# Transformer layers: feed-forward, attention, Mamba scan and mixture of experts

A Trainium2 kernel in raw Bass, and a series of changes to it. Each change is traced through the code, then its result is given.

The kernel keeps the activations `X` in SBUF and runs the feed-forward block `ffn0`, then `attention`, then stages such as `mamba` and `experts` on the tiles `RB`, `FB` and `WE` opened after `early.close()`. Each engine is driven through a `Line`, whose call waits for tokens, issues one instruction and returns that engine's semaphore count; `Slots` hands out PSUM banks and buffers together with the tokens that free them. In `mamba`, `enter` projects and convolves a chunk, `steps_of` makes the step sizes and the `bc` rows, `states` scans 16 states for two channel blocks at a time, and `leave` projects back into `X`. `spread_b` and `bring_c` select one row pair of `bc` with a column of `HOT` and spread it over 128 partitions by a matmul. `weave` interleaves these generators by rate, so program order per engine follows from the rates, while order between engines comes from the tokens.

## The inputs

The reference program's inputs, by name, type and shape:

~~~text
L0_attn_x: float32 [1, 1024, 256]
L0_attn_Wq: float32 [256, 256]
L0_attn_bq: float32 [256]
L0_attn_Wk: float32 [256, 256]
L0_attn_bk: float32 [256]
L0_attn_Wv: float32 [256, 256]
L0_attn_bv: float32 [256]
L0_attn_Wo: float32 [256, 256]
L0_attn_bo: float32 [256]
L0_ffn_w1: float32 [1024, 256]
L0_ffn_b1: float32 [1024]
L0_ffn_w2: float32 [256, 1024]
L0_ffn_b2: float32 [256]
L1_attn_in_proj_weight: float32 [1024, 256]
L1_attn_conv1d_weight: float32 [512, 4]
L1_attn_x_proj_weight: float32 [160, 512]
L1_attn_dt_proj_weight: float32 [512, 128]
L1_attn_dt_proj_bias: float32 [512]
L1_attn_A_log: float32 [512, 16]
L1_attn_D: float32 [512]
L1_attn_out_proj_weight: float32 [256, 512]
L1_ffn_centroids: float32 [16, 256]
L1_ffn_gate_bias: float32 [16]
L1_ffn_wg_s: float32 [256, 256]
L1_ffn_wu_s: float32 [256, 256]
L1_ffn_wd_s: float32 [256, 256]
L1_ffn_wg: float32 [16, 256, 128]
L1_ffn_wu: float32 [16, 256, 128]
L1_ffn_wd: float32 [16, 128, 256]
~~~

## The kernel

This version passes the check below. Parts that the changes do not touch are left out, as marked.

~~~python
from contextlib import ExitStack
import numpy as np
import concourse.bass as bass
from concourse import mybir
F = mybir.dt.float32
R = mybir.dt.float32r
BF = mybir.dt.bfloat16
U32 = mybir.dt.uint32
ALU = mybir.AluOpType
ACT = mybir.ActivationFunctionType
AX = mybir.AxisListType.X
P = 128
S = 1024
D = 256
NT = S // P
CH = 512
NCH = S // CH
TC = CH // P
FF = 1024
NH = 16
DI = 512
DN = 16
NE = 16
EPS = 1e-5
NB = (2 * S + NE * (P - 1)) // P
WB = 4
CONST = {}
# ... lines 28 to 32 left out
NCONST = _at
WSTAGE = {"qkv": 1536, "o": 512, "in": 2048, "xp": 768, "dt": 512, "outw": 1024, "cen": 32, "sh": 1536}
class Line:
    def __init__(self, engine, sem):
        self.e, self.sem, self.n, self.waited = engine, sem, 0, {}
    def wait(self, *tokens):
        for t in tokens:
            if t is None:
                continue
            if isinstance(t, list):
                self.wait(*t)
                continue
            key, sem, v = t
            if self.waited.get(key, 0) < v:
                self.waited[key] = v
                self.e.wait_ge(sem, v)
    def __call__(self, fn, *tokens, inc=True):
        self.wait(*tokens)
        if not inc:
            fn(self.e)
            return None
        self.n += 1
        fn(self.e).then_inc(self.sem, 1)
        return (self.sem.name, self.sem, self.n)
    @property
    def last(self):
        return (self.sem.name, self.sem, self.n) if self.n else None
class Slots:
    def __init__(self, items):
        self.free = [(i, []) for i in items]
    def get(self):
        return self.free.pop(0)
    def put(self, item, *tokens):
        self.free.append((item, list(tokens)))
class Area:
    def __init__(self, t, n):
        self.t, self.n, self.at = t, n, 0
    def take(self, n):
        a = self.at
        self.at += n
        assert self.at <= self.n, (self.at, self.n)
        return self.t[:, a:a + n]
def build(nc, d):
    ctx = ExitStack()
    with ctx:
        def sb(name, shape, dt):
            return ctx.enter_context(nc.sbuf_tensor(name, shape, dt))
        nsem = [0]
        def sem(name):
            nsem[0] += 1
            return ctx.enter_context(nc.semaphore(name))
        PS = ctx.enter_context(nc.psum_tensor("PS", [P, 8, 512], F))
        X = sb("X", [P, NT, D], F)
        C = sb("C", [P, NCONST], F)
# ... lines 87 to 89 left out
        XN = sb("XN", [P, 2, 2, NCH, CH], R)
        HOT = sb("HOT", [P, 32], R)
        TRI = sb("TRI", [P, 2 * P], BF)
        SM = sb("SM", [P, 320], F)
        early = ExitStack()
        NRA, NFA = 22528, 17792
        RA = early.enter_context(nc.sbuf_tensor("RA", [P, NRA], R))
        FA = early.enter_context(nc.sbuf_tensor("FA", [P, NFA], F))
        GX = nc.dram_tensor("GX", [NB * P, D], F, kind="Internal").ap()
        GY = nc.dram_tensor("GY", [NB * P, D], F, kind="Internal").ap()
# ... lines 100 to 105 left out
        def cst(name):
            a, n = CONST[name]
            return C[:, a:a + n]
# ... lines 109 to 111 left out
            def __init__(self, name):
                self.sem, self.n = sem(name), 0
            def __call__(self, out, in_, *tokens):
                sp.wait(*tokens)
                self.n += 16
                nc.sync.dma_start(out, in_).then_inc(self.sem, 16)
                return (self.sem.name, self.sem, self.n)
        def everyone():
            return [x.last for x in lines]
        banks = Slots([PS[:, i, :] for i in range(8)])
        def mm(out, lhsT, rhs, start, stop, *tokens, inc=False, skip=False):
            return pe(lambda e: e.matmul(out, lhsT, rhs, start=start, stop=stop, skip_group_check=skip),
                      *tokens, inc=inc)
        def group(out, pairs, *tokens, start=True, stop=True, skip=False):
            t = None
            for i, (a, b) in enumerate(pairs):
                t = mm(out, a, b, start and i == 0, stop and i == len(pairs) - 1,
                       *(tokens if i == 0 else ()), inc=i == len(pairs) - 1, skip=skip)
            return t
        def three(a, b):
            return [(a[0], b[0]), (a[1], b[0]), (a[0], b[1])]
        def tr(out, in_, *tokens, inc=True):
            return pe(lambda e: e.matmul(out, in_, ident, start=True, stop=True, is_transpose=True),
                      *tokens, inc=inc)
        def split(hi, lo, src, *tokens, on=None):
            on = on or act
            if on is act:
                t1 = act(lambda e: e.activation(hi, src, ACT.Copy), *tokens)
            else:
                t1 = on(lambda e: e.tensor_copy(hi, src), *tokens)
            t2 = dve(lambda e: e.tensor_tensor(lo, src, hi.bitcast(F), ALU.subtract), t1, *tokens)
            return [t1, t2]
# ... lines 144 to 184 left out
        def norm(ch, tmps, st, t_in, t_xnfree, pair=False):
# ... lines 186 to 192 left out
            a = pool(lambda e: e.tensor_scalar(rs, mv[:, :, 1], EPS, None, ALU.add), tk)
            a = pool(lambda e: e.tensor_tensor(rs, rs, mhalf, ALU.pow), a, t_eps)
            if pair:
                bp, f0 = banks2.get()
# ... lines 197 to 217 left out
        def xn(k, ch, a=0, b=CH):
            return (XN[:, 0, k, ch, a:b], XN[:, 1, k, ch, a:b])
        def ffn0(t_in):
            bar = everyone()
            ra, fa = Area(RA, NRA), Area(FA, NFA)
            H = [ra.take(8 * CH).rearrange("p (f n) -> p f n", f=8) for _ in range(2)]
# ... lines 224 to 230 left out
            for ch in range(NCH):
# ... lines 232 to 234 left out
                xa = X[:, ch * TC:ch * TC + TC, :]
                t_b = pool(lambda e: e.tensor_tensor(xa, xa, b2h.unsqueeze(1).broadcast_to([P, TC, D]), ALU.add),
                           t_n, t_b2h)
                accs = [banks.get() for _ in range(TC)]
                t_h = []
                def down(f):
                    for i in range(TC):
                        acc, fr = accs[i]
                        t = group(acc[:, 0:D], [(Hh[:, f, i * P:i * P + P], W2Q[:, f, :]),
                                                (Hl[:, f, i * P:i * P + P], W2Q[:, f, :])],
                                  t_h[f], t_w2q, *(fr if f == 0 else ()), start=f == 0, stop=f == 7)
                        if f == 7:
                            accs[i] = (acc, t)
                    t_hfree[f] = t
# ... lines 249 to 268 left out
            return t_out
        def chain(*gens):
            for g_ in gens:
                yield from g_
        def weave(*gens):
            live_ = [[g_, n_, 0.0] for g_, n_ in gens]
            while live_:
                for x in list(live_):
                    x[2] += x[1]
                    while x[2] >= 1:
                        x[2] -= 1
                        if next(x[0], live_) is live_:
                            live_.remove(x)
                            break
        def stage_of():
            return [FA[:, NFA - 3072:NFA - 1536], FA[:, NFA - 1536:NFA]]
        wst = stage_of()
        ch_w = [Chan("s_wst0"), Chan("s_wst1")]
        def attention(t_in):
# ... lines 288 to 293 left out
            KT = ra.take(8 * S).rearrange("p (j n) -> p j n", j=8)
            QT = ra.take(8 * CH).rearrange("p (j n) -> p j n", j=8)
# ... lines 296 to 298 left out
            V = fa.take(8 * 512).rearrange("p (t n) -> p t n", t=8)
            PT = Slots([fa.take(CH) for _ in range(16)])
            LAG = 2
# ... lines 302 to 306 left out
            M = fa.take(16)
# ... lines 308 to 319 left out
            Qv = Qall.bitcast(F).rearrange("p (t h c) -> p (t h) c", t=TC, c=64)
            pads.append(pool(lambda e: e.memset(Qv[:, :, 32:48], 0.0)))
            zq = pool(lambda e: e.memset(QT.bitcast(F), 0.0))
            kv = kk.bitcast(F).rearrange("p (t h c) -> p (t h) c", t=2, c=64)
            pads.append(pool(lambda e: e.memset(kv[:, :, 32:34], -1.0)))
            pads.append(pool(lambda e: e.memset(kv[:, :, 34:48], 0.0)))
            vv = V.rearrange("p t (h c) -> p (t h) c", c=32)
            pads.append(pool(lambda e: e.memset(vv[:, :, 16:17], 1.0)))
            pads.append(pool(lambda e: e.memset(vv[:, :, 17:32], 0.0)))
            t_out = [None] * NT
            Q4 = Qall.rearrange("p (t h c) -> p t h c", t=TC, c=64)
# ... lines 331 to 345 left out
            def project(ch):
                qkv0, f0_ = sets.get()
                tmps = Slots([qkv0[1][:, 0:256], qkv0[1][:, 256:512], qkv0[2][:, 0:256], qkv0[2][:, 256:512]])
                tmps.free = [(x, list(f0_)) for x, _ in tmps.free]
                t_xn, t_n = norm(ch, tmps, sts_[ch], t_in, None, pair=True)
                sets.put(qkv0, *[f for _, f in tmps.free])
                xa = X[:, ch * TC:ch * TC + TC, :]
                bo = cst("bo").unsqueeze(1).broadcast_to([P, TC, D])
                t_b = pool(lambda e: e.tensor_tensor(xa, xa, bo, ALU.add), t_n, t_c)
                if ch:
                    z_ = pool(lambda e: e.memset(Qv[:, :, 32:34], 0.0), shared["qfree"])
                else:
                    z_ = pads
                t_q, late = [], []
                yield
                for i in range(TC):
                    t = ch * TC + i
                    A = [xn(k, ch, i * P, i * P + P) for k in range(2)]
# ... lines 364 to 376 left out
                    banks2.put(bk, r1, r2)
                    cs = cst("CC")[:, t * 16:t * 16 + 16].unsqueeze(1).broadcast_to([P, 32, 16])
                    q3 = qk.rearrange("p (h c) -> p h c", c=16)
                    o3 = t1b.rearrange("p (h c) -> p h c", c=16)
                    w3 = t2b.rearrange("p (h c) -> p h c", c=16)
                    se = cst("SS")[:, t * 16:t * 16 + 8].unsqueeze(1).broadcast_to([P, 32, 8])
                    so = cst("SS")[:, t * 16 + 8:t * 16 + 16].unsqueeze(1).broadcast_to([P, 32, 8])
                    a = pool(lambda e: e.tensor_tensor(o3, q3, cs, ALU.mult), r1, *fs)
                    b = dve(lambda e: e.tensor_tensor(w3[:, :, 0:8], q3[:, :, 8:16], se, ALU.mult), r1)
                    c = dve(lambda e: e.tensor_tensor(w3[:, :, 8:16], q3[:, :, 0:8], so, ALU.mult))
# ... lines 387 to 394 left out
                    e1 = act(lambda e: e.activation(Q3[:, :, 0:16], rq, ACT.Copy), z_, shared["qfree"])
                    g2 = act(lambda e: e.activation(K3[:, :, 16:32], rk, ACT.Copy))
                    e2 = act(lambda e: e.activation(Q3[:, :, 48:64], rq, ACT.Copy))
                    g3 = dve(lambda e: e.tensor_tensor(K3[:, :, 48:64], rk, K3[:, :, 0:16].bitcast(F), ALU.subtract), g1)
                    e3 = dve(lambda e: e.tensor_tensor(Q3[:, :, 16:32], rq, Q3[:, :, 0:16].bitcast(F), ALU.subtract), e1)
                    sets.put(st, e3, e2, g3, g2)
                    t_q.append([e1, e2, e3])
                    yield
                    late.append((t, i, ks, [g1, g2, g3]))
                    if i:
                        keys(*late.pop(0))
# ... lines 406 to 409 left out
            def turn(ch, g, toks, free):
                bk, fr = banks2.get()
                for b in range(2):
                    j = 2 * g + b
                    for i in range(TC):
                        p = tr(bk[:, b, i * P:i * P + P], Qall[:, i * 1024 + j * P:i * 1024 + j * P + P].bitcast(F),
                               toks, *fr, inc=b == 1 and i == TC - 1)
                q4 = QT[:, 4 * (g % 2):4 * (g % 2) + 4, :].rearrange("p (h b) n -> p h b n", b=2)
                tk = [dve(lambda e: e.tensor_copy(q4[0:64, :, 0, :], bk[0:64]), p, free),
                      act(lambda e: e.activation(q4[64:128, :, 1, :], bk[64:128], ACT.Copy), p, free)]
                banks2.put(bk, *tk)
                return tk, p
            def maxima(ch, g):
# ... lines 423 to 431 left out
                def score(out, i, hh, c0, c1, start, stop, *toks, inc=False):
                    return mm(out, QT[:, 4 * (g % 2) + hh, i * P:i * P + P], KT[:, 2 * g + hh // 2, c0:c1], start, stop,
                              *toks, inc=inc)
                for i in range(TC):
                    w = (ch * TC + i) * P
                    if i % 2 == 0:
                        bk, fr = banks2.get()
                        for u in range(2):
                            m = mm(bk[:, u, :], identb, maskS.unsqueeze(1).broadcast_to([P, 4, P]), True, False, t_c16, tq, kt_, *fr)
                            for s_ in range(4):
                                d0 = w + s_ // 2 * P
# ... lines 443 to 454 left out
                    for h0 in range(0, 4, per):
                        bk, fr = banks2.get()
                        if per == 1:
                            flat = bk.rearrange("p b n -> p (b n)")
                            score(flat[:, 0:512], i, h0, 0, 512, True, True, tq, kt_, *fr)
                            m = score(flat[:, 512:w], i, h0, 512, w, True, True, inc=True)
                            r = dve(lambda e: e.reduce_max(N3[:, i, h0:h0 + 1], flat[:, 0:w], AX), m, t_m)
                        else:
                            for u in range(per):
                                m = score(bk[:, u % 2, (u // 2) * w:(u // 2) * w + w], i, h0 + u, 0, w, True, True, tq, kt_,
                                          *fr, inc=u == per - 1)
                            src = bk[:, :, 0:hpb * w].rearrange("p b (h n) -> p b h n", h=hpb)
# ... lines 467 to 478 left out
            def heads(ch, g):
# ... lines 480 to 483 left out
                def pv(kt, slots):
                    c0 = max(0, (kt - ch * TC) * P)
                    for hh in range(4):
                        pt, te = slots[hh]
                        t = mm(acc[0][32 * hh:32 * hh + 32, c0:CH], V[:, kt, (4 * g + hh) * 32:(4 * g + hh) * 32 + 32],
                               pt[:, c0:CH], kt == 0, kt == nk - 1, te, *acc[1], inc=hh == 3)
                    for pt, te in slots:
                        PT.put(pt, t)
                    return t
                for kt in range(nk + LAG):
                    if kt < nk:
                        slots = []
                        c0 = max(0, (kt - ch * TC) * P)
                        for hh in range(4):
                            bk, fr = banksT.get()
                            pt, fp = PT.get()
                            t = mm(bk[:, c0:CH], KT[:, 2 * g + hh // 2, kt * P:kt * P + P], QT[:, 4 * (g % 2) + hh, c0:CH],
                                   True, True, tq2, *fr, inc=True)
                            te = act(lambda e: e.activation(pt[:, c0:], bk[:, c0:], ACT.Exp, scale=0.25), t, *fp)
                            banksT.put(bk, te)
                            if kt >= ch * TC:
                                dd = pt[:, c0:c0 + P]
                                te = pool(lambda e: e.affine_select(out=dd, in_=dd, compare_op=ALU.is_ge, fill=0.0, base=0,
                                                                    pattern=[[1, P]], channel_multiplier=-1), te)
                            slots.append((pt, te))
# ... lines 509 to 526 left out
                o4 = att[:, :, g * 64:g * 64 + 64].rearrange("p t (h c) -> p t h c", c=16)
                a = dve(lambda e: e.tensor_tensor(o4, b4[:, :, :, 0:16], r3.unsqueeze(3).broadcast_to([P, TC, 4, 16]),
                                                  ALU.mult), a, shared["att"])
                shared["rc"] = a
                banksT.put(bk, a)
            def output(ch):
# ... lines 533 to 539 left out
                AT = [XN[:, s_, :, ch, :] for s_ in range(2)]
# ... lines 541 to 543 left out
                for i in range(TC):
                    bk, fr = banksT.get()
                    A = [[a[:, k, i * P:i * P + P] for a in AT] for k in range(2)]
# ... lines 547 to 552 left out
                    yield
            weave((project(0), 1))
            weave((maxima(0, 0), 1))
            for g in range(3):
                weave((maxima(0, g + 1), 1), (heads(0, g), 1))
            weave((chain(heads(0, 3), output(0)), 1), (project(1), 0.6))
            weave((maxima(1, 0), 1))
            for g in range(3):
                weave((maxima(1, g + 1), 0.5), (heads(1, g), 1))
            weave((heads(1, 3), 1))
            weave((output(1), 1))
            return t_out
        nmoe = [0]
# ... lines 566 to 570 left out
        def experts(t_in):
# ... lines 572 to 578 left out
            WS = [[ra.take(768) for _ in range(2)] for _ in range(2)]
            H = Slots([[ra.take(CH) for _ in range(2)] for _ in range(3)])
            st_, cen = [fa.take(40) for _ in range(NCH)], fa.take(32)
            XT = fa.take(NT * D).rearrange("p (t n) -> p t n", t=NT)
# ... lines 583 to 606 left out
            for ch in range(NCH):
                for i in range(TC):
                    A = [xn(k, ch, i * P, i * P + P) for k in range(2)]
# ... lines 610 to 612 left out
            def t8(n):
                return small.take(NT * n).rearrange("p (t e) -> p t e", t=NT)
# ... lines 615 to 624 left out
            banks.put(bk, a)
            gb = cst("gb").unsqueeze(1).broadcast_to([P, NT, 16])
            b = dve(lambda e: e.tensor_tensor(bi, aff, gb, ALU.add), a)
            tops = [dve(lambda e: e.max(top[:, i, :], bi[:, i, :]), b) for i in range(NT)]
            ixs = [dve(lambda e: e.max_index(ix[:, i, :], top[:, i, :], bi[:, i, :]), tops[i]) for i in range(NT)]
            io = cst("iota")[:, 0:16].unsqueeze(1).broadcast_to([P, NT, 16])
            c1 = dve(lambda e: e.tensor_tensor(o1, io, ix[:, :, 0:1].broadcast_to([P, NT, 16]), ALU.is_equal), ixs)
            c2 = dve(lambda e: e.tensor_tensor(o2, io, ix[:, :, 1:2].broadcast_to([P, NT, 16]), ALU.is_equal), ixs)
            c = dve(lambda e: e.tensor_tensor(mb, o1, o2, ALU.add), c1, c2)
            bk, fr = banks.get()
# ... lines 635 to 640 left out
            def down(n, ch, hh, tt):
                for i in range(TC):
                    t = ch * TC + i
                    acc, f_ = accs[t // 2]
                    o = acc[:, (t % 2) * D:(t % 2) * D + D]
                    fin[t] = group(o, three([x[:, i * P:i * P + P] for x in hh], [x[:, 512:768] for x in WS[n]]), tt,
                                   *(f_ if n == 0 else ()), start=n == 0 and t % 2 == 0, stop=n == 1, skip=True)
                H.put(hh, fin[t])
            def gateup(n, ch):
                bg, fg = banks.get()
                bu, fu = banks.get()
                X2 = [xn(k, ch) for k in range(2)]
                w = WS[n]
                mg = group(bg, [q for k in range(2) for q in three([x[:, k * 256:k * 256 + P] for x in w], X2[k])],
                           t_ws[n], t_xns[ch], *fg)
                mu = group(bu, [q for k in range(2) for q in three([x[:, k * 256 + P:k * 256 + 2 * P] for x in w], X2[k])], *fu)
                s_, fs = bufs.get()
                t = act(lambda e: e.activation(s_, bg, ACT.Silu), mg, *fs)
                banks.put(bg, t)
                return n, ch, bu, mu, s_, t
            def middle(n, ch, bu, mu, s_, t):
                h, fh = bufs.get()
                t = dve(lambda e: e.scalar_tensor_tensor(h, s_, 0.1, bu, ALU.mult, ALU.mult), t, mu, *fh)
                banks.put(bu, t)
                bufs.put(s_, t)
                hh, fhh = H.get()
                tt = split(hh[0], hh[1], h, t, *fhh, on=dve)
                bufs.put(h, *tt)
                return n, ch, hh, tt
            cb, cf = bufs.get()
            g0 = gateup(0, 0)
            r = bk[:, 0:128].rearrange("p (t e) -> p t e", e=16)
# ... lines 673 to 680 left out
            c = dve(lambda e: e.tensor_scalar(base, base, float(P), None, ALU.mult), c)
            c = dve(lambda e: e.tensor_tensor(bi, r, base.unsqueeze(1).broadcast_to([P, NT, 16]), ALU.add), c)
            banks.put(bk, c)
            t_i = []
            for o, s_, ii in ((o1, s1, i1), (o2, s2, i2)):
                x = top_ = cmp_ if False else None
                a = dve(lambda e: e.tensor_tensor(cb[:, 0:128].rearrange("p (t e) -> p t e", e=16), bi, o, ALU.mult), c, *cf, *t_i[-1:])
                a = dve(lambda e: e.reduce_sum(s_, cb[:, 0:128].rearrange("p (t e) -> p t e", e=16), AX), a)
                t_i.append(dve(lambda e: e.tensor_copy(ii, s_), a))
            pool.wait(t_i, t_n, t_gx if u_ == 0 else None, t_gxfree[0])
            for t in range(NT):
                for ii in (i1, i2):
                    nc.gpsimd.indirect_dma_start(GX, bass.IndirectOffsetOnAxis(ap=ii[:, t:t + 1], axis=0), XT[:, t, :],
                                                 None).then_inc(s_scat, 16)
            t_sc = (s_scat.name, s_scat, 16 * 2 * NT * (u_ + 1))
            cmp0 = cb[0:1, 0:NB * 16].rearrange("p (b e) -> p b e", e=16)
            a = dve(lambda e: e.tensor_tensor(cmp0, cst("iota")[0:1, 0:NB].unsqueeze(2).broadcast_to([1, NB, 16]),
                                              endb[0:1, :].unsqueeze(1).broadcast_to([1, NB, 16]), ALU.is_ge), ce, t_i)
            a = dve(lambda e: e.reduce_sum(es[0:1, 0:NB], cmp0, AX), a)
            bufs.put(cb, a)
            t_e = dve(lambda e: e.tensor_scalar(eid[0:1, 0:NB], es[0:1, 0:NB], float(NE - 1), 768.0, ALU.min, ALU.mult), a)
            a1 = dve(lambda e: e.tensor_tensor(o1, o1, aff, ALU.mult), t_i)
# ... lines 703 to 711 left out
            m0 = middle(*g0)
            g2 = gateup(1, 0)
            m1 = middle(*g1)
            down(*m0)
            g3 = gateup(1, 1)
            m2 = middle(*g2)
            down(*m1)
            m3 = middle(*g3)
# ... lines 720 to 733 left out
            def fetch(gi):
                a, b = groups[gi]
                x_, f_ = xin.get()
                t = ch_g[gi % 2](x_.rearrange("p (b n) -> p b n", n=D)[:, 0:b - a, :], gx3[:, a:b, :], t_sc, *f_)
                return x_, t
# ... lines 739 to 758 left out
            def stage2(pi, xt, t):
# ... lines 760 to 762 left out
                for u in range(a, b):
# ... lines 764 to 766 left out
                    for k in range(2):
                        m = mm(bk[:, (u - a) * D:(u - a) * D + D], xt[:, (u - a) * D + k * P:(u - a) * D + k * P + P],
                               WE[:, bass.ds(v + k * 256, 256)], k == 0, k == 1, t, t_we, *fr, inc=u == b - 1 and k == 1)
                xts.put(xt, m)
# ... lines 771 to 781 left out
            def stage3(pi, regs, h_, q):
                a, b = pairs[pi]
                bk, fr = banks.get()
                for u in range(b - a):
                    p = tr(bk[:, u * P:u * P + P], h_[:, u * P:u * P + P], q, *fr, inc=u == b - a - 1)
                hb.put(h_, p)
                ht, fh = hts.get()
                w = (b - a) * P
                t = dve(lambda e: e.tensor_copy(ht[:, 0:w], bk[:, 0:w]), p, *fh)
                banks.put(bk, t)
                return regs, ht, t
            def stage4(pi, regs, ht, t):
                a, b = pairs[pi]
                bk, fr = banks.get()
                for u in range(a, b):
                    v = regs[u - a]
                    m = mm(bk[:, (u - a) * D:(u - a) * D + D], ht[:, (u - a) * P:(u - a) * P + P],
                           WE[:, bass.ds(v + 512, 256)], True, True, t, *fr, inc=u == b - 1)
                hts.put(ht, m)
                gi = a // WB
# ... lines 802 to 828 left out
            t_gxfree[0] = [gs[-1][1], gs[-2][1]]
            pool.wait(t_st)
            t_out = [None] * NT
            for t in range(NT):
                ys_ = []
                for ii in (i1, i2):
                    y_, f_ = yg.get()
                    pool.wait(*f_)
                    nc.gpsimd.indirect_dma_start(y_, None, GY, bass.IndirectOffsetOnAxis(ap=ii[:, t:t + 1], axis=0))\
                        .then_inc(s_gath[t], 16)
# ... lines 839 to 849 left out
        def mamba(t_in):
# ... lines 851 to 854 left out
            def wsplit(name, n, i):
                out = [ra.take(n) for _ in range(2)]
                tk = []
                for a in range(0, n, 1536):
                    b = min(n, a + 1536)
                    t = ch_w[i % 2](wst[i % 2][:, 0:b - a], d[name][:, a:b], bar, wst_free[i % 2])
                    tt = split(out[0][:, a:b], out[1][:, a:b], wst[i % 2][:, 0:b - a], t, on=dve)
                    wst_free[i % 2] = tt
                    tk += tt
                    i += 1
                return out, tk, i
# ... lines 866 to 872 left out
            DT = [ra.take(CH) for _ in range(2)]
# ... lines 874 to 898 left out
            xns = [norm(ch, tmps, sts[ch], t_in, None)[0] for ch in range(NCH)]
            got, free = {}, {"xr": None, "xc2": None, "dt": None}
            def enter(ch):
                xr = xrs[ch]
                if ch:
                    t_z = dve(lambda e: e.tensor_copy(xr[:, :, 0:3], xrs[0][:, :, 512:515]), free["xr"])
                else:
                    t_z = dve(lambda e: e.memset(xr[:, :, 0:3], 0.0))
                tr_, tc_, tz_, tx_ = [], [], [], []
                for m in range(8):
                    bk, fr = banks.get()
                    g = group(bk, [q for k in range(2) for q in three([w[:, k, m * P:m * P + P] for w in W3], xn(k, ch))],
                              xns[ch], t_wi, *fr)
                    if m < 4:
                        a = act(lambda e: e.activation(xr[:, m, 3:515], bk, ACT.Copy), g, t_z)
                        tx_.append(a)
                        free["xr"] = list(tx_)
                    else:
                        a = act(lambda e: e.activation(sz[ch][:, m - 4, :], bk, ACT.Silu), g)
                        tz_.append(a)
                    banks.put(bk, a)
                    yield
                for w in range(4):
                    for m in range(4):
                        v = xc[ch][:, m, :]
                        c_ = cw[:, 4 * m + w:4 * m + w + 1]
                        if w == 0:
                            tc_.append(dve(lambda e: e.tensor_scalar(v, xr[:, m, 0:512], c_, None, ALU.mult), tx_[m], t_z))
                        else:
                            tc_[m] = dve(lambda e: e.scalar_tensor_tensor(v, xr[:, m, w:w + 512], c_, v, ALU.mult, ALU.add), tc_[m])
                    yield
                got["x", ch] = [act(lambda e, v=xc[ch][:, m, :]: e.activation(v, v, ACT.Silu), tc_[m]) for m in range(4)]
                got["z", ch] = tz_
                yield
            def steps_of(ch):
                t_xc = []
                for m in range(4):
                    v = xc[ch][:, m, :]
                    t_xc.append(split(XC2[0][:, m, :], XC2[1][:, m, :], v, got["x", ch][m], free["xc2"], on=dve))
                    yield
                bd, fd = banks.get()
                g1 = group(bd, [q for k in range(4) for q in three([w[:, k, 0:P] for w in X3], [x[:, k, :] for x in XC2])],
                           t_xc, t_wx, *fd)
                t_dd = split(DT[0], DT[1], bd, g1, free["dt"])
                banks.put(bd, *t_dd)
                yield
                bb, fb = banks.get()
                g2 = group(bb[0:64, :], [q for k in range(4) for q in three([w[:, k, P:P + 64] for w in X3],
                                                                            [x[:, k, :] for x in XC2])], *fb)
                free["xc2"] = g2
                bc = BCs[ch]
                a = act(lambda e: e.activation(bc[0:64, :], bb[0:64, :], ACT.Copy), g2)
                t_bb = dve(lambda e: e.tensor_tensor(bc[32:64, :], bb[32:64, :], bc[32:64, :].bitcast(F), ALU.subtract), a)
                banks.put(bb, t_bb)
                got["b", ch] = t_bb
                yield
                dd = []
                for m in range(4):
                    bk, fr = banks.get()
                    g = group(bk, three([w[:, m, :] for w in D3], DT), t_dd, t_wd, *fr)
                    b = cst("dtb")[:, m:m + 1]
                    v, u = dl[ch][:, m, :], uu[ch][:, m, :]
                    a = act(lambda e: e.activation(v, bk, ACT.Abs, bias=b), g)
                    r = act(lambda e: e.activation(u, bk, ACT.Relu, bias=b), g)
                    banks.put(bk, a, r)
                    dd.append((v, u, a, r))
                    yield
                free["dt"] = g
                ee = [act(lambda e, v=v: e.activation(v, v, ACT.Exp, scale=-1.0), a) for v, u, a, r in dd]
                yield
                ll = [act(lambda e, v=v: e.activation(v, v, ACT.Ln, bias=1.0), x) for (v, u, a, r), x in zip(dd, ee)]
                yield
                t_dl, t_u = [], []
                for m in range(4):
                    v, u, _, r = dd[m]
                    a = dve(lambda e: e.tensor_tensor(v, v, u, ALU.add), ll[m], r)
                    t_dl.append(a)
                    t_u.append(dve(lambda e: e.tensor_tensor(u, v, xc[ch][:, m, :], ALU.mult), a, got["x", ch][m]))
                    yield
                got["dl", ch], got["u", ch] = t_dl, t_u
            def states(ch, m0):
                t_bb, t_dl, t_u = got["b", ch], got["dl", ch], got["u", ch]
                bc = BCs[ch]
                cb, cfree = cbs.get()
                live = {}
                pend = []
                ys = {m: yb2.get() for m in (m0, m0 + 1)}
                gy = {}
                def spread_b(n):
                    bb, f_ = bbs.get()
                    return bb, mm(bb, HOT[0:64, n:n + 1].broadcast_to([64, P]), bc[0:64, :], True, True, t_bb, t_hot,
                                  *f_, inc=True)
                def store_b(bb, g):
                    s_, f_ = bs.get()
                    t = act(lambda e: e.activation(s_, bb, ACT.Copy), g, *f_)
                    bbs.put(bb, t)
                    return s_, t
                def bring_c(n):
                    return mm(cb, HOT[0:64, 16 + n:17 + n].broadcast_to([64, P]), bc[0:64, :], True, True,
                              *live.get("c", cfree), inc=True)
                def close():
                    n, m, h_, t3 = pend.pop(0)
                    c_, fc_ = shc.get()
                    t4 = dve(lambda e: e.tensor_tensor(c_, h_, cb, ALU.mult), t3, tc[n], *fc_)
                    sh.put(h_, t4, live.get("s"))
                    live["c"] = [t4]
                    if m > m0 and n + 1 < DN:
                        tc[n + 1] = bring_c(n + 1)
                    yb, fy = ys[m]
                    gy[m] = mm(yb, ident, c_, n == 0, n == DN - 1, t4, *(fy if n == 0 else ()), inc=True)
                    shc.put(c_, gy[m])
                nb = store_b(*spread_b(0))
                tc = {0: bring_c(0)}
                for n in range(DN):
                    Bs, t_B = nb
                    for m in (m0, m0 + 1):
                        if m == m0 and n + 1 < DN:
                            gb = spread_b(n + 1)
                        k = 16 * m + n
                        a_, fa_ = ab.get()
                        t1 = act(lambda e: e.activation(a_, dl[ch][:, m, :], ACT.Exp, scale=An[:, k:k + 1]), t_dl[m], t_an, *fa_)
                        b_, fb_ = sbb.get()
                        t2 = pool(lambda e: e.tensor_tensor(b_, uu[ch][:, m, :], Bs, ALU.mult), t_u[m], t_B, *fb_)
                        h_, fh_ = sh.get()
                        init = state[:, k:k + 1] if ch else 0.0
                        t3 = dve(lambda e: e.tensor_tensor_scan(h_, a_, b_, init, ALU.mult, ALU.add), t1, t2, t_st, *fh_)
                        ab.put(a_, t3)
                        sbb.put(b_, t3)
                        if len(pend) == 2:
                            close()
                        if m > m0 and n + 1 < DN:
                            nb = store_b(*gb)
                        if ch + 1 < NCH:
                            live["s"] = dve(lambda e: e.tensor_copy(state[:, k:k + 1], h_[:, CH - 1:CH]), t3)
                        pend.append((n, m, h_, t3))
                        yield
                    bs.put(Bs, t2)
                while pend:
                    close()
                got["s"] = live.get("s")
                cbs.put(cb, *live["c"])
                for m in (m0, m0 + 1):
                    yb, _ = ys[m]
                    u = uu[ch][:, m, :]
                    a = dve(lambda e: e.scalar_tensor_tensor(u, xc[ch][:, m, :], cst("Dp")[:, m:m + 1], yb, ALU.mult, ALU.add),
                            gy[m])
                    yb2.put(yb, a)
                    a = dve(lambda e: e.tensor_tensor(u, u, sz[ch][:, m, :], ALU.mult), a, got["z", ch][m])
                    got["ys", ch].append(split(XC2[0][:, m, :], XC2[1][:, m, :], u, a, free["xc2"], on=dve))
                    yield
            def leave(ch):
                for i in range(TC):
                    bk, fr = banks.get()
                    g = group(bk[:, 0:D], [q for k in range(4) for q in three([x[:, k, i * P:i * P + P] for x in XC2],
                                                                              [w[:, k, :] for w in P3])], got["ys", ch], t_wp, *fr)
                    xt = X[:, ch * TC + i, :]
                    a = dve(lambda e: e.tensor_tensor(xt, bk[:, 0:D], xt, ALU.add), g)
                    banks.put(bk, a)
                    t_out[ch * TC + i] = a
                    yield
                free["xc2"] = g
            got["ys", 0], got["ys", 1] = [], []
            weave((chain(enter(0), steps_of(0)), 1), (chain(range(8), enter(1)), 1))
            yb2, ab, cbs, bbs = Slots([]), Slots([]), Slots([]), Slots([])
            for s_, n_ in ((yb2, 2), (ab, 2), (cbs, 1), (bbs, 1)):
                s_.free = [banks.get() for _ in range(n_)]
            weave((chain(states(0, 0), states(0, 2)), 1), (steps_of(1), 1))
            t_st = got["s"]
            weave((chain(states(1, 0), states(1, 2)), 1), (leave(0), 0.5))
            got["we"] = [Chan(f"s_wf{i}")(WE[:, i * 4096:i * 4096 + 4096], d["wr"][:, i * 4096:i * 4096 + 4096], got["ys", 0])
                         for i in range(3)]
            for s_ in (yb2, ab, cbs, bbs):
                for b_, f_ in s_.free:
                    banks.put(b_, *f_)
            for _ in leave(1):
                pass
            t_we.extend(got["we"])
            return t_out
        class Pairs:
            def get(self):
                if not self.own:
                    raise AssertionError
                return self.own.pop(0)
            def put(self, bk, *tokens):
                self.own.append((bk, list(tokens)))
        banks2 = Pairs()
        banksT = Slots([])
        def lend():
            frs = {}
            got = [banks.get() for _ in range(8)]
            for b, f in got:
                frs[b.offset] = (b, f)
            order = sorted(frs)
            lst = [frs[o] for o in order]
            banks2.own = [(PS[:, 2 * i:2 * i + 2, :], lst[2 * i][1] + lst[2 * i + 1][1]) for i in range(2)]
            banksT.free = lst[4:7]
            banks.put(lst[7][0], *lst[7][1])
        def unlend():
            for bk, f in banks2.own:
                banks.put(bk[:, 0, :], *f)
                banks.put(bk[:, 1, :], *f)
            banks2.own = []
            for b, f in banksT.free:
                banks.put(b, *f)
        zt = FA[:, 14000:14000 + D]
        t_zero = pool(lambda e: e.memset(zt, 0.0))
        t_gx = Chan("s_gz")(GX.rearrange("(b p) d -> p b d", p=P), zt.unsqueeze(1).broadcast_to([P, NB, D]), t_zero, t_w2q)
        t = ffn0(t_x)
        for ln in lines:
            ln.wait(t_gx)
        lend()
        t = attention(t)
        unlend()
        early.close()
        NRA, NFA = 10240, 17088
        WE = sb("WE", [P, NE * 768], F)
        RA = sb("RB", [P, NRA], R)
        FA = sb("FB", [P, NFA], F)
# ... lines 1117 to 1127 left out
def layout(i):
    f = np.float32
    x = np.asarray(i["L0_attn_x"])[0]
    def kt(w, k):
        return np.ascontiguousarray(w.reshape(k, P, -1).transpose(1, 0, 2))
# ... lines 1133 to 1140 left out
    CC = np.concatenate([cos, cos], axis=1).reshape(NT, P, 16).transpose(1, 0, 2).reshape(P, NT * 16)
    SS = np.concatenate([-sin, sin], axis=1).reshape(NT, P, 16).transpose(1, 0, 2).reshape(P, NT * 16)
# ... lines 1143 to 1146 left out
    def rows(v):
        return np.broadcast_to(np.asarray(v)[None, :], (P, len(v)))
    def cols(v, k):
        return np.asarray(v).reshape(k, P, -1).transpose(1, 0, 2).reshape(P, -1)
# ... lines 1151 to 1181 left out
def kernel(**inputs):
# ... lines 1183 to 1187 left out
    for k, v in arrays.items():
        d[k[3:]] = nc.dram_tensor(k, v.shape, mybir.dt.from_np(v.dtype), kind="ExternalInput").ap()
    d["out"] = nc.dram_tensor("out", (P, NT, D), F, kind="ExternalOutput").ap()
# ... lines 1191 to 1195 left out
~~~

## The check

Each version is built for the chip and then run in the instruction-level simulator with its race detector on. The run must end, and the outputs must be finite and agree with the reference within bounds. A version can fail by a data race (a PSUM bank conflict among them), a semaphore race, a deadlock, NaN or inf, wrong values, a read of memory that it has not written, or a refusal by the build. The simulator fills memory that was never written with NaN and refuses most reads of bytes that still belong to an earlier tile.

## Change 1, to the kernel above

This one passes the check and is taken as given; some later changes start from it.

~~~diff
--- before.py
+++ after.py
@@ -947,10 +947,11 @@
                                                                             [x[:, k, :] for x in XC2])], *fb)
                 free["xc2"] = g2
                 bc = BCs[ch]
+                z = dve(lambda e: e.memset(bc[64:128, :].bitcast(F), 0.0), g2)
                 a = act(lambda e: e.activation(bc[0:64, :], bb[0:64, :], ACT.Copy), g2)
                 t_bb = dve(lambda e: e.tensor_tensor(bc[32:64, :], bb[32:64, :], bc[32:64, :].bitcast(F), ALU.subtract), a)
                 banks.put(bb, t_bb)
-                got["b", ch] = t_bb
+                got["b", ch] = [t_bb, z]
                 yield
                 dd = []
                 for m in range(4):
@@ -986,7 +987,7 @@
                 gy = {}
                 def spread_b(n):
                     bb, f_ = bbs.get()
-                    return bb, mm(bb, HOT[0:64, n:n + 1].broadcast_to([64, P]), bc[0:64, :], True, True, t_bb, t_hot,
+                    return bb, mm(bb, HOT[:, n:n + 1].broadcast_to([P, P]), bc, True, True, t_bb, t_hot,
                                   *f_, inc=True)
                 def store_b(bb, g):
                     s_, f_ = bs.get()
@@ -1062,9 +1063,9 @@
             yb2, ab, cbs, bbs = Slots([]), Slots([]), Slots([]), Slots([])
             for s_, n_ in ((yb2, 2), (ab, 2), (cbs, 1), (bbs, 1)):
                 s_.free = [banks.get() for _ in range(n_)]
-            weave((chain(states(0, 0), states(0, 2)), 1), (steps_of(1), 1))
+            weave((chain(states(0, 0), states(0, 2)), 1), (steps_of(1), 0.4))
             t_st = got["s"]
-            weave((chain(states(1, 0), states(1, 2)), 1), (leave(0), 0.5))
+            weave((chain(states(1, 0), states(1, 2)), 1), (leave(0), 0.2))
             got["we"] = [Chan(f"s_wf{i}")(WE[:, i * 4096:i * 4096 + 4096], d["wr"][:, i * 4096:i * 4096 + 4096], got["ys", 0])
                          for i in range(3)]
             for s_ in (yb2, ab, cbs, bbs):
~~~

## Change 2, on top of change 1

This one passes the check and is taken as given; some later changes start from it.

~~~diff
--- before.py
+++ after.py
@@ -995,7 +995,7 @@
                     bbs.put(bb, t)
                     return s_, t
                 def bring_c(n):
-                    return mm(cb, HOT[0:64, 16 + n:17 + n].broadcast_to([64, P]), bc[0:64, :], True, True,
+                    return mm(cb, HOT[:, 16 + n:17 + n].broadcast_to([P, P]), bc, True, True,
                               *live.get("c", cfree), inc=True)
                 def close():
                     n, m, h_, t3 = pend.pop(0)
~~~

## Change 3, on top of change 2

~~~diff
--- before.py
+++ after.py
@@ -1063,9 +1063,9 @@
             yb2, ab, cbs, bbs = Slots([]), Slots([]), Slots([]), Slots([])
             for s_, n_ in ((yb2, 2), (ab, 2), (cbs, 1), (bbs, 1)):
                 s_.free = [banks.get() for _ in range(n_)]
-            weave((chain(states(0, 0), states(0, 2)), 1), (steps_of(1), 0.4))
+            weave((chain(states(0, 0), states(0, 2)), 1), (steps_of(1), 1))
             t_st = got["s"]
-            weave((chain(states(1, 0), states(1, 2)), 1), (leave(0), 0.2))
+            weave((chain(states(1, 0), states(1, 2)), 1), (leave(0), 0.3))
             got["we"] = [Chan(f"s_wf{i}")(WE[:, i * 4096:i * 4096 + 4096], d["wr"][:, i * 4096:i * 4096 + 4096], got["ys", 0])
                          for i in range(3)]
             for s_ in (yb2, ab, cbs, bbs):
~~~

The change raises the `weave` rate of `steps_of(1)` from 0.4 to 1 and that of `leave(0)` from 0.2 to 0.3. Two things are to be checked: whether `leave(0)` issues its last read of `XC2` and sets `free["xc2"]` before `states(1, 0)` writes `XC2`, and whether `steps_of(1)` finds a free entry in `banks` at each `get` while `states` holds six.

`leave(0)` yields four times, once per `i`, and sets `free["xc2"] = g` on its fifth `next`. At rate 0.3 the fourth call, with the last read of `XC2`, falls in pass 14 (0.3 × 14 = 4.2), and the fifth in pass 17 (5.1). `states(1, 0)` yields 32 times in its `n`, `m` loops, so its first `split` into `XC2` comes in pass 33. That `split` takes the `g` of `leave(0)`; matmuls complete in program order, so `g` covers all four groups.

`banks` starts with eight entries, and `s_.free = [banks.get() for _ in range(n_)]` removes 2 + 2 + 1 + 1 = 6. `steps_of(1)` gets `bd`, `bb` and four times `bk`, and puts each back before the `yield` of the same step. For PSUM banks `states` draws on `yb2`, `ab`, `cbs` and `bbs` alone, so every `get` finds two entries.

At rate 1, `free["xc2"] = g2` is set in pass 6, ahead of the `split` of `states(0, 0)` in pass 33.

Verdict: it passes the check.

Result: the version passed the check.

## Change 4, on top of change 2

~~~diff
--- before.py
+++ after.py
@@ -947,7 +947,7 @@
                                                                             [x[:, k, :] for x in XC2])], *fb)
                 free["xc2"] = g2
                 bc = BCs[ch]
-                z = dve(lambda e: e.memset(bc[64:128, :].bitcast(F), 0.0), g2)
+                z = pool(lambda e: e.memset(bc[64:128, :].bitcast(F), 0.0), g2)
                 a = act(lambda e: e.activation(bc[0:64, :], bb[0:64, :], ACT.Copy), g2)
                 t_bb = dve(lambda e: e.tensor_tensor(bc[32:64, :], bb[32:64, :], bc[32:64, :].bitcast(F), ALU.subtract), a)
                 banks.put(bb, t_bb)
@@ -1063,9 +1063,9 @@
             yb2, ab, cbs, bbs = Slots([]), Slots([]), Slots([]), Slots([])
             for s_, n_ in ((yb2, 2), (ab, 2), (cbs, 1), (bbs, 1)):
                 s_.free = [banks.get() for _ in range(n_)]
-            weave((chain(states(0, 0), states(0, 2)), 1), (steps_of(1), 0.4))
+            weave((chain(states(0, 0), states(0, 2)), 1), (steps_of(1), 1))
             t_st = got["s"]
-            weave((chain(states(1, 0), states(1, 2)), 1), (leave(0), 0.2))
+            weave((chain(states(1, 0), states(1, 2)), 1), (leave(0), 0.3))
             got["we"] = [Chan(f"s_wf{i}")(WE[:, i * 4096:i * 4096 + 4096], d["wr"][:, i * 4096:i * 4096 + 4096], got["ys", 0])
                          for i in range(3)]
             for s_ in (yb2, ab, cbs, bbs):
~~~

The change moves the memset of `bc[64:128, :]` from the vector engine to Pool and raises the `weave` rates of `steps_of(1)` and `leave(0)` to 1 and 0.3. Two things are to be checked: whether `spread_b` and `bring_c` read `bc` only after the Pool token `z` is waited for, and whether `leave(0)` finishes reading `XC2` before `states(1, 0)` overwrites it.

`got["b", ch] = [t_bb, z]` reaches the `mm` in `spread_b`, where `Line.wait` turns it into a wait on the vector semaphore and one on Pool's. `bring_c(0)` follows on the same `Line`, so both read `bc` after `z`. `leave(0)` at rate 0.3 issues its last `XC2` read in pass 14 and sets `free["xc2"]` in pass 17; `states(1, 0)` writes `XC2` in pass 33.

Pool's own order decides. `steps_of(1)` at rate 1 issues its memset in pass 6, between the `t2` for `n` = 2, second `m`, and the `t2` for `n` = 3, first `m`. The memset starts at partition 64, so Q7 core 0 writes partitions 64 to 79; the 128-partition `t2` has core 4 write them.

That `t2` waits for a `t_u` of chunk 0, for `t_B`, which rests on `spread_b(3)` from pass 5 under `got["b", 0]`, and for a `t3` already issued. All precede chunk 1's `z`. Nothing makes Pool wait for the memset, so the two writes race.

Verdict: it fails with a data race.

Result: the version failed with a data race.

~~~text
RaceCondition: Serialization hazard (Pool instruction with Q7 core 0 writing SBUF partitions 64-79 then Pool instruction with Q7 core 4 writing SBUF partitions 64-79): the earlier instruction is Pool instruction #217 and engine Pool is only synchronized with Pool instructions through #216 when the current instruction issues; two Q7 cores both reading, or both writing, the same 16 SBUF partitions at the same time can corrupt data and hang the Pool engine (seen on trn2 hardware). Make the Pool engine wait for the earlier instruction's completion before it issues the current one.
Earlier instruction:
I-6568 :  PL Memset wait:S[s_pe]>=744 out=[dt.float32@XN_set+262656:[[4096, 64], [1, 512]]] mode=Const constant=0  update:S[s_pool]++1
Current instruction:
[cut]
~~~

## Change 5, on top of change 1

~~~diff
--- before.py
+++ after.py
@@ -951,7 +951,7 @@
                 a = act(lambda e: e.activation(bc[0:64, :], bb[0:64, :], ACT.Copy), g2)
                 t_bb = dve(lambda e: e.tensor_tensor(bc[32:64, :], bb[32:64, :], bc[32:64, :].bitcast(F), ALU.subtract), a)
                 banks.put(bb, t_bb)
-                got["b", ch] = [t_bb, z]
+                got["b", ch] = t_bb
                 yield
                 dd = []
                 for m in range(4):
@@ -987,7 +987,7 @@
                 gy = {}
                 def spread_b(n):
                     bb, f_ = bbs.get()
-                    return bb, mm(bb, HOT[:, n:n + 1].broadcast_to([P, P]), bc, True, True, t_bb, t_hot,
+                    return bb, mm(bb, HOT[0:64, n:n + 1].broadcast_to([64, P]), bc[0:64, :], True, True, t_bb, t_hot,
                                   *f_, inc=True)
                 def store_b(bb, g):
                     s_, f_ = bs.get()
~~~

The change returns `spread_b` to 64 partitions and `got["b", ch]` to `t_bb` alone, keeping the vector-engine memset of `bc[64:128, :]` and the `weave` rates 0.4 and 0.2. Two things are to be checked: whether every remaining reader of `bc` stays within partitions 0 to 63, and whether `steps_of(1)` and `leave(0)` issue their `XC2` reads before `states` refills it.

`spread_b` again reads `bc[0:64, :]`, and `bring_c` in the version it starts from reads `bc[0:64, :]` too. The memset's rows 64 to 127 meet neither matmul. Dropping `z` from the list also removes no wait: `z` and `t_bb` are counts on one semaphore, and `z` is issued first on `dve`. `Line.wait` on `[t_bb, z]` waits for the larger count and then skips the smaller through `self.waited.get(key, 0) < v`. With `t_bb` alone the emitted wait is identical, and it still covers the memset.

`steps_of(1)` issues its last `XC2` read and sets `free["xc2"] = g2` on its sixth `next`. At rate 0.4 twelve have run by the end of pass 32, and `states(0, 0)`, after 32 yields, first writes `XC2` in pass 33. `leave(0)` at rate 0.2 issues its fourth and last group in pass 20 and sets `free["xc2"] = g` in pass 25; `states(1, 0)` writes in pass 33. Each `split` takes the token of the final matmul reader, and matmuls complete in program order.

Verdict: it passes the check.

Result: the version passed the check.
